# DLRM tower: transposes pipelined one tile ahead of the pairwise dots, separate PSUM banks for tile and one-hot staging, and dot-product evacuation shared by VectorE and ScalarE

A Trainium2 kernel in raw Bass, reviewed for correctness before it was run.

## The reference

~~~python
import numpy as np
import jax
import jax.numpy as jnp
def _softmax(x, axis=-1):
    return jax.nn.softmax(x, axis=axis)
def _gelu(x):
    return jax.nn.gelu(x, approximate=True)
def _silu(x):
    return jax.nn.silu(x)
def _sigmoid(x):
    return jax.nn.sigmoid(x)
def _layernorm(x, axis=-1, eps=1e-05):
    m = jnp.mean(x, axis=axis, keepdims=True)
    v = jnp.var(x, axis=axis, keepdims=True)
    return (x - m) / jnp.sqrt(v + eps)
def _scatter_add(tgt, idx, src, axis=0):
    return tgt.at[idx].add(src)
def _segment_sum(src, seg, n):
    return jax.ops.segment_sum(src, seg, n)
kernel_name = 'mk_dlrm_tower_d1_rec_r8_2e50d0'
def setup_inputs(seed: int=0):
    np.random.seed(seed)
    _w = jnp.asarray
    def _rec_inputs():
        import jax
        import jax.numpy as jnp
        _tk = jax.random.key(seed)
        dense_ctx = jax.random.normal(jax.random.fold_in(_tk, 190), (2048, 16), jnp.float32)
        ids = jnp.stack([jax.random.randint(jax.random.fold_in(_tk, 200 + f), (2048,), 0, v, jnp.int32) for f, v in enumerate([1250, 12500, 1000, 1000, 1250, 1250, 1000, 1000, 1000, 125000, 12500, 12500, 1000, 12500, 1250, 12500, 1000, 1250, 1250, 1000, 12500, 1250, 1000, 12500, 1000, 12500, 1000])], axis=1)
        tbl_0 = 0.05 * jax.random.normal(jax.random.fold_in(_tk, 500 + 0), (1250, 128), jnp.float32)
        tbl_1 = 0.05 * jax.random.normal(jax.random.fold_in(_tk, 500 + 1), (12500, 128), jnp.float32)
        tbl_2 = 0.05 * jax.random.normal(jax.random.fold_in(_tk, 500 + 2), (1000, 128), jnp.float32)
        tbl_3 = 0.05 * jax.random.normal(jax.random.fold_in(_tk, 500 + 3), (1000, 128), jnp.float32)
        tbl_4 = 0.05 * jax.random.normal(jax.random.fold_in(_tk, 500 + 4), (1250, 128), jnp.float32)
        tbl_5 = 0.05 * jax.random.normal(jax.random.fold_in(_tk, 500 + 5), (1250, 128), jnp.float32)
        tbl_6 = 0.05 * jax.random.normal(jax.random.fold_in(_tk, 500 + 6), (1000, 128), jnp.float32)
        tbl_7 = 0.05 * jax.random.normal(jax.random.fold_in(_tk, 500 + 7), (1000, 128), jnp.float32)
        tbl_8 = 0.05 * jax.random.normal(jax.random.fold_in(_tk, 500 + 8), (1000, 128), jnp.float32)
        tbl_9 = 0.05 * jax.random.normal(jax.random.fold_in(_tk, 500 + 9), (125000, 128), jnp.float32)
        tbl_10 = 0.05 * jax.random.normal(jax.random.fold_in(_tk, 500 + 10), (12500, 128), jnp.float32)
        tbl_11 = 0.05 * jax.random.normal(jax.random.fold_in(_tk, 500 + 11), (12500, 128), jnp.float32)
        tbl_12 = 0.05 * jax.random.normal(jax.random.fold_in(_tk, 500 + 12), (1000, 128), jnp.float32)
        tbl_13 = 0.05 * jax.random.normal(jax.random.fold_in(_tk, 500 + 13), (12500, 128), jnp.float32)
        tbl_14 = 0.05 * jax.random.normal(jax.random.fold_in(_tk, 500 + 14), (1250, 128), jnp.float32)
        tbl_15 = 0.05 * jax.random.normal(jax.random.fold_in(_tk, 500 + 15), (12500, 128), jnp.float32)
        tbl_16 = 0.05 * jax.random.normal(jax.random.fold_in(_tk, 500 + 16), (1000, 128), jnp.float32)
        tbl_17 = 0.05 * jax.random.normal(jax.random.fold_in(_tk, 500 + 17), (1250, 128), jnp.float32)
        tbl_18 = 0.05 * jax.random.normal(jax.random.fold_in(_tk, 500 + 18), (1250, 128), jnp.float32)
        tbl_19 = 0.05 * jax.random.normal(jax.random.fold_in(_tk, 500 + 19), (1000, 128), jnp.float32)
        tbl_20 = 0.05 * jax.random.normal(jax.random.fold_in(_tk, 500 + 20), (12500, 128), jnp.float32)
        tbl_21 = 0.05 * jax.random.normal(jax.random.fold_in(_tk, 500 + 21), (1250, 128), jnp.float32)
        tbl_22 = 0.05 * jax.random.normal(jax.random.fold_in(_tk, 500 + 22), (1000, 128), jnp.float32)
        tbl_23 = 0.05 * jax.random.normal(jax.random.fold_in(_tk, 500 + 23), (12500, 128), jnp.float32)
        tbl_24 = 0.05 * jax.random.normal(jax.random.fold_in(_tk, 500 + 24), (1000, 128), jnp.float32)
        tbl_25 = 0.05 * jax.random.normal(jax.random.fold_in(_tk, 500 + 25), (12500, 128), jnp.float32)
        tbl_26 = 0.05 * jax.random.normal(jax.random.fold_in(_tk, 500 + 26), (1000, 128), jnp.float32)
        _rk = jax.random.fold_in(_tk, 7)
        W_top1 = 0.0521996 * jax.random.normal(jax.random.fold_in(_tk, 801), (367, 512), jnp.float32)
        W_top2 = 0.0441942 * jax.random.normal(jax.random.fold_in(_tk, 802), (512, 256), jnp.float32)
        W_top3 = 0.0625 * jax.random.normal(jax.random.fold_in(_tk, 803), (256, 1), jnp.float32)
        b_top1 = jnp.zeros((512,), jnp.float32)
        b_top2 = jnp.zeros((256,), jnp.float32)
        return (dense_ctx, ids, tbl_0, tbl_1, tbl_2, tbl_3, tbl_4, tbl_5, tbl_6, tbl_7, tbl_8, tbl_9, tbl_10, tbl_11, tbl_12, tbl_13, tbl_14, tbl_15, tbl_16, tbl_17, tbl_18, tbl_19, tbl_20, tbl_21, tbl_22, tbl_23, tbl_24, tbl_25, tbl_26, W_top1, b_top1, W_top2, b_top2, W_top3)
    dense_ctx, ids, tbl_0, tbl_1, tbl_2, tbl_3, tbl_4, tbl_5, tbl_6, tbl_7, tbl_8, tbl_9, tbl_10, tbl_11, tbl_12, tbl_13, tbl_14, tbl_15, tbl_16, tbl_17, tbl_18, tbl_19, tbl_20, tbl_21, tbl_22, tbl_23, tbl_24, tbl_25, tbl_26, W_top1, b_top1, W_top2, b_top2, W_top3 = _rec_inputs()
    def _L0_rec_setup():
        import jax, jax.numpy as jnp
        import numpy as np
        def _tri_indices(num_feas):
            return np.array([i * num_feas + j for j in range(1, num_feas) for i in range(j)], dtype=np.int32)
        key = jax.random.key(seed)
        batch, num_feas, embed_dim = (2048, 27, 128)
        inputs = jax.random.normal(key, (batch, num_feas, embed_dim), dtype=jnp.float32)
        return {'inputs': inputs, 'num_feas': num_feas}
    _L0_rec_all = _L0_rec_setup()
    _L0_rec_in = {k: v for k, v in _L0_rec_all.items() if k in ()}
    del _L0_rec_all
    return {'dense_ctx': dense_ctx, 'ids': ids, 'tbl_0': tbl_0, 'tbl_1': tbl_1, 'tbl_2': tbl_2, 'tbl_3': tbl_3, 'tbl_4': tbl_4, 'tbl_5': tbl_5, 'tbl_6': tbl_6, 'tbl_7': tbl_7, 'tbl_8': tbl_8, 'tbl_9': tbl_9, 'tbl_10': tbl_10, 'tbl_11': tbl_11, 'tbl_12': tbl_12, 'tbl_13': tbl_13, 'tbl_14': tbl_14, 'tbl_15': tbl_15, 'tbl_16': tbl_16, 'tbl_17': tbl_17, 'tbl_18': tbl_18, 'tbl_19': tbl_19, 'tbl_20': tbl_20, 'tbl_21': tbl_21, 'tbl_22': tbl_22, 'tbl_23': tbl_23, 'tbl_24': tbl_24, 'tbl_25': tbl_25, 'tbl_26': tbl_26, 'W_top1': W_top1, 'b_top1': b_top1, 'W_top2': W_top2, 'b_top2': b_top2, 'W_top3': W_top3}
def reference(dense_ctx, ids, tbl_0, tbl_1, tbl_2, tbl_3, tbl_4, tbl_5, tbl_6, tbl_7, tbl_8, tbl_9, tbl_10, tbl_11, tbl_12, tbl_13, tbl_14, tbl_15, tbl_16, tbl_17, tbl_18, tbl_19, tbl_20, tbl_21, tbl_22, tbl_23, tbl_24, tbl_25, tbl_26, W_top1, b_top1, W_top2, b_top2, W_top3):
    import jax
    import jax.numpy as jnp
    def _L0_rec_ref(inputs, num_feas):
        import jax, jax.numpy as jnp
        import numpy as np
        def _tri_indices(num_feas):
            return np.array([i * num_feas + j for j in range(1, num_feas) for i in range(j)], dtype=np.int32)
        dot = jnp.einsum('bnd,bmd->bnm', inputs, inputs)
        idx = jnp.asarray(_tri_indices(num_feas))
        flat = dot.reshape(inputs.shape[0], num_feas * num_feas)
        return flat[:, idx]
    e = jnp.stack([tbl_0[ids[:, 0]], tbl_1[ids[:, 1]], tbl_2[ids[:, 2]], tbl_3[ids[:, 3]], tbl_4[ids[:, 4]], tbl_5[ids[:, 5]], tbl_6[ids[:, 6]], tbl_7[ids[:, 7]], tbl_8[ids[:, 8]], tbl_9[ids[:, 9]], tbl_10[ids[:, 10]], tbl_11[ids[:, 11]], tbl_12[ids[:, 12]], tbl_13[ids[:, 13]], tbl_14[ids[:, 14]], tbl_15[ids[:, 15]], tbl_16[ids[:, 16]], tbl_17[ids[:, 17]], tbl_18[ids[:, 18]], tbl_19[ids[:, 19]], tbl_20[ids[:, 20]], tbl_21[ids[:, 21]], tbl_22[ids[:, 22]], tbl_23[ids[:, 23]], tbl_24[ids[:, 24]], tbl_25[ids[:, 25]], tbl_26[ids[:, 26]]], axis=1)
    z = _L0_rec_ref(e, 27)
    z = z.reshape(z.shape[0], -1)
    h = jnp.concatenate([z, dense_ctx], axis=1)
    h = jnp.maximum(h @ W_top1 + b_top1, 0.0)
    h = jnp.maximum(h @ W_top2 + b_top2, 0.0)
    y = h @ W_top3
    return y
_drawn_inputs = setup_inputs
def setup_inputs(seed=0):
    import zlib
    import numpy as np
    out = dict(_drawn_inputs(seed))
    spreads = {'b_top1': (0.0, 0.1), 'b_top2': (0.0, 0.1)}
    factors = {}
    for name, (base, spread) in spreads.items():
        noise = np.random.default_rng([zlib.crc32(name.encode()), seed]).standard_normal(out[name].shape)
        drawn = base * np.exp(spread * noise) if base else spread * noise
        out[name] = jnp.asarray(drawn.astype(out[name].dtype))
    for name, factor in factors.items():
        out[name] = (out[name] * factor).astype(out[name].dtype)
    return out
~~~

## The kernel before

This version passed the check below.

~~~python
import concourse.bass as bass
from concourse import mybir
from contextlib import ExitStack
P = 128
BATCH, D = 2048, 128
FEATURES = 27
DENSE = 16
SIZES = [1250, 12500, 1000, 1000, 1250, 1250, 1000, 1000, 1000, 125000, 12500, 12500, 1000, 12500, 1250,
         12500, 1000, 1250, 1250, 1000, 12500, 1250, 1000, 12500, 1000, 12500, 1000]
ONEHOT = [2, 3, 6, 7, 8, 12, 16, 19]
GATHERED = [f for f in range(FEATURES) if f not in ONEHOT]
SLOTS = GATHERED + ONEHOT
NG, NO = len(GATHERED), len(ONEHOT)
BLK = 256
BLOCKS = BATCH // BLK
TILES = BLK // P
QUAD = 4
NQ = BLK // QUAD
PAD = P // QUAD
VOCAB = 1000
CHUNKS = 8
VP = VOCAB // CHUNKS
HALF = CHUNKS // 2
GROUPS = [range(a, min(a + 4, NG)) for a in range(0, NG, 4)]
NGR = len(GROUPS)
PAIRS_OH = NO // 2
LEAD_UNITS = PAIRS_OH
BLOCK_UNITS = TILES * NGR + PAIRS_OH
QUADS_BANK = 4
UNIT_BANKS = 2
UNIT_Q = QUADS_BANK * UNIT_BANKS
UNITS = NQ // UNIT_Q
UNITS_TILE = UNITS // TILES
SQ = FEATURES * FEATURES
H1, H2 = 512, 256
M1, M2 = H1 // P, H2 // P
MLP_STEPS = M1 + M2 + 1
STRIDE = FEATURES + 1
KMAX = 13
I_CHUNKS = [(0, 9), (9, 18), (18, 26)]
DENSE_HALF = DENSE // 2
DENSE_AT = 9 * KMAX
FAR_AT = 8 * KMAX
K_ROWS = [DENSE_AT + DENSE_HALF, DENSE_AT + DENSE_HALF, FAR_AT + 13]
def onehot_unit(v):
    return NGR + v if v < 2 else 2 * NGR + v
def tile_unit(q, last):
    return q * (NGR + (0 if last else 2))
def build(nc, ids_gather, ids_onehot, dense, tables, w1, b1, w2, b2, w3, y):
    f32, f32r, i32 = mybir.dt.float32, mybir.dt.float32r, mybir.dt.int32
    ALU = mybir.AluOpType
    ACT = mybir.ActivationFunctionType
    dots_dram = nc.dram_tensor("dots_dram", (BLOCKS, SQ, QUAD, NQ), f32).ap()
    with ExitStack() as ctx:
        def sb(name, shape, dt):
            return ctx.enter_context(nc.sbuf_tensor(name, shape, dt))
        def pb(name, shape):
            return ctx.enter_context(nc.psum_tensor(name, shape, f32))
        def sem(name):
            return ctx.enter_context(nc.semaphore(name))
        tab_hi = sb("tab_hi", [P, NO, CHUNKS, D], f32r)
        tab_lo = sb("tab_lo", [P, NO, CHUNKS, D], f32r)
        emb = sb("emb", [P, 2, BLK, PAD], f32)
        rows = sb("rows", [P, TILES, NG, D], f32)
        idx = sb("idx", [P, 2 * TILES, NG], i32)
        idb = sb("idb", [P, 4, BLK], i32)
        mask = sb("mask", [P, 2, HALF, BLK], f32r)
        dots = sb("dots", [P, 2, FEATURES, NQ], f32)
        zT = sb("zT", [P, 2, 3, BLK], f32)
        w1_sb = sb("w1_sb", [P, 3, H1], f32)
        w2_sb = sb("w2_sb", [P, M1, H2], f32)
        w3_sb = sb("w3_sb", [P, M2], f32)
        b1_sb = sb("b1_sb", [P, M1], f32)
        b2_sb = sb("b2_sb", [P, M2], f32)
        h1 = sb("h1", [P, M1, BLK], f32)
        h2 = sb("h2", [P, M2, BLK], f32)
        y_sb = sb("y_sb", [1, 2, BLK], f32)
        ident = sb("ident", [P, P], f32)
        cmp_i = sb("cmp_i", [P, CHUNKS], i32)
        cmp = sb("cmp", [P, CHUNKS], f32)
        staged = emb[0:VP, 1, :, :].rearrange("p a s -> p (a s)").rearrange(
            "p (f n) -> p f n", f=NO)
        emb_ps = pb("emb_ps", [P, 2, 512])
        dots_ps = pb("dots_ps", [P, 2, UNIT_BANKS, 512])
        mlp_ps = pb("mlp_ps", [P, 2, 512])
        table_in = [sem(f"table_in{f}") for f in range(NO)]
        idx_in = [sem(f"idx_in{k}") for k in range(2 * TILES)]
        idb_in = [sem(f"idb_in{k}") for k in range(4)]
        weights_in = sem("weights_in")
        gathered = [[sem(f"gathered{q}_{g}") for g in range(NGR)] for q in range(TILES)]
        ident_zeroed = sem("ident_zeroed")
        ident_ready = sem("ident_ready")
        cmp_iota = sem("cmp_iota")
        cmp_ready = sem("cmp_ready")
        hi_ready = sem("hi_ready")
        lo_ready = sem("lo_ready")
        pads_zero = sem("pads_zero")
        mask_ready = sem("mask_ready")
        mask_used = sem("mask_used")
        tile_full = sem("tile_full")
        emb_ps_empty = sem("emb_ps_empty")
        dots_ps_full = sem("dots_ps_full")
        dots_ps_empty = sem("dots_ps_empty")
        mlp_ps_full = sem("mlp_ps_full")
        mlp_ps_empty = sem("mlp_ps_empty")
        dots_out = [sem(f"dots_out{k}") for k in range(2)]
        z_in = [sem(f"z_in{k}") for k in range(2)]
        MLP_CREDIT, DOTS_CREDIT, Y_CREDIT = MLP_STEPS, 1, 2
        dots_stored = sem("dots_stored")
        y_stored = sem("y_stored")
        y_out = [sem(f"y_out{k}") for k in range(2)]
        block = ctx.enter_context(nc.Block())
        def unit0(b):
            return LEAD_UNITS + BLOCK_UNITS * b
        def run_blocks(engine, step):
            step(0, 0, 0)
            with engine.Fori(0, BLOCKS // 2 - 1) as pair:
                step(2 * pair + 1, 1, pair)
                step(2 * pair + 2, 0, pair + 1)
            step(BLOCKS - 1, 1, BLOCKS // 2 - 1)
        def is_int(x, v):
            return isinstance(x, int) and x == v
        @block.sync
        def _(sp):
            sp.sem_inc(dots_stored, DOTS_CREDIT)
            sp.sem_inc(y_stored, Y_CREDIT)
            def load_idx(b, parity, nth):
                for q in range(TILES):
                    k = parity * TILES + q
                    sp.dma_start(idx[:, k, :], ids_gather[:, bass.ds((b * TILES + q) * NG, NG)]
                                 ).then_inc(idx_in[k], 16)
            def load_idb(b, f):
                sp.dma_start(idb[:, f % 4, :],
                             ids_onehot[f:f + 1, bass.ds(b * BLK, BLK)].broadcast_to([P, BLK])
                             ).then_inc(idb_in[f % 4], 16)
            def store_y(b, parity):
                sp.wait_ge(mlp_ps_empty, MLP_CREDIT + MLP_STEPS * (b + 1))
                sp.dma_start(y[0:1, bass.ds(b * BLK, BLK)], y_sb[0:1, parity, :]).then_inc(y_out[parity], 16)
            load_idx(0, 0, 0)
            for f in range(4):
                load_idb(0, f)
            for f in range(NO):
                for a, z in ((0, 112), (112, VP)):
                    sp.dma_start(staged[a:z, f, :],
                                 tables[ONEHOT[f]].rearrange("(p c) d -> p (c d)", c=CHUNKS)[a:z, :]
                                 ).then_inc(table_in[f], 16)
            row = 0
            for c in range(3):
                sp.dma_start(w1_sb[0:K_ROWS[c], c, :], w1[row:row + K_ROWS[c], :]).then_inc(weights_in, 16)
                row += K_ROWS[c]
            sp.dma_start(w2_sb[:, :, :], w2.rearrange("(m p) n -> p m n", p=P)).then_inc(weights_in, 16)
            sp.dma_start(w3_sb[:, :], w3).then_inc(weights_in, 16)
            sp.dma_start(b1_sb[:, :], b1).then_inc(weights_in, 16)
            sp.dma_start(b2_sb[:, :], b2).then_inc(weights_in, 16)
            for f in range(4, NO + 4):
                sp.wait_ge(mask_ready, 2 * (f - 4) + 2)
                load_idb(f // NO, f % NO)
            def step(b, parity, nth):
                last = is_int(b, BLOCKS - 1)
                if not last:
                    if not is_int(b, 0):
                        sp.wait_ge(tile_full, TILES * NGR * b)
                    load_idx(b + 1, 1 - parity, nth)
                    for f in range(4, NO + 4):
                        sp.wait_ge(mask_ready, 2 * (NO * (b + 1) + f - 4) + 2)
                        load_idb(b + 1 + f // NO, f % NO)
                if not is_int(b, 0):
                    store_y(b - 1, 1 - parity)
                sp.wait_ge(dots_ps_empty, UNITS * b + UNITS)
                square = dots_dram[bass.ds(b, 1), :, :, :].rearrange(
                    "o (i j) s g -> (o i) j s g", j=FEATURES)
                for s in range(QUAD):
                    sp.dma_start(square[:, :, s, :], dots[PAD * s:PAD * s + FEATURES, parity, :, :]
                                 ).then_inc(dots_out[parity], 16)
                if not is_int(b, 0):
                    sp.wait_ge(mlp_ps_empty, MLP_STEPS * b)
                sp.wait_ge(dots_out[parity], 16 * QUAD * (nth + 1))
                sp.sem_inc(dots_stored, 1)
                if not is_int(b, 0):
                    sp.wait_ge(y_out[1 - parity], 16 * (nth + (1 if parity == 1 else 0)))
                    sp.sem_inc(y_stored, 1)
                flat = dots_dram[bass.ds(b, 1), 0:STRIDE * 26, :, :].rearrange(
                    "o (i c) s g -> (o i) c (s g)", c=STRIDE)
                for c, (a, z) in enumerate(I_CHUNKS):
                    sp.dma_start(zT[0:(z - a) * KMAX, parity, c, :], flat[a:z, 1:KMAX + 1, :]
                                 ).then_inc(z_in[parity], 16)
                sp.dma_start(zT[FAR_AT:FAR_AT + 13, parity, 2, :], flat[0:13, KMAX + 1, :]
                             ).then_inc(z_in[parity], 16)
                for c in range(2):
                    sp.dma_start(zT[DENSE_AT:DENSE_AT + DENSE_HALF, parity, c, :],
                                 dense[c * DENSE_HALF:(c + 1) * DENSE_HALF, bass.ds(b * BLK, BLK)]
                                 ).then_inc(z_in[parity], 16)
            run_blocks(sp, step)
            store_y(BLOCKS - 1, 1)
            for k in range(2):
                sp.wait_ge(y_out[k], 16 * (BLOCKS // 2))
            for k in range(4):
                sp.wait_ge(idb_in[k], 16 * (2 * BLOCKS + 1))
        @block.gpsimd
        def _(pool):
            nc.gpsimd.iota(cmp_i[:, :], pattern=[[1, CHUNKS]], base=0, channel_multiplier=CHUNKS
                           ).then_inc(cmp_iota, 1)
            nc.gpsimd.memset(ident[:, :], 0.0).then_inc(ident_zeroed, 1)
            pool.wait_ge(ident_zeroed, 1)
            nc.gpsimd.affine_select(out=ident[:, :], in_=ident[:, :], compare_op=ALU.not_equal, fill=1.0,
                                    base=0, pattern=[[-1, P]], channel_multiplier=1).then_inc(ident_ready, 1)
            groups_read = pool.alloc_register("groups_read")
            idx_count = [pool.alloc_register(f"idx_count{k}") for k in range(2)]
            for reg in [groups_read] + idx_count:
                pool.reg_mov(reg, 0)
            def step(b, parity, nth):
                pool.reg_add(idx_count[parity], idx_count[parity], 16)
                for q in range(TILES):
                    k = parity * TILES + q
                    for g, group in enumerate(GROUPS):
                        if not is_int(b, 0):
                            pool.reg_add(groups_read, groups_read, 1)
                        pool.wait_ge(ident_ready, 1)
                        if g == 0:
                            pool.wait_ge(idx_in[k], idx_count[parity])
                        if not is_int(b, 0):
                            pool.wait_ge(tile_full, groups_read)
                        for r in group:
                            nc.gpsimd.indirect_dma_start(
                                rows[:, q, r, :], None, tables[GATHERED[r]][:, :],
                                bass.IndirectOffsetOnAxis(idx[:, k, r:r + 1], 0)).then_inc(gathered[q][g], 16)
            run_blocks(pool, step)
        @block.scalar
        def _(act):
            act.sem_inc(mlp_ps_empty, MLP_CREDIT)
            for f in range(NO):
                act.wait_ge(table_in[f], 32)
                nc.scalar.copy(tab_hi[0:VP, f, :, :], staged[:, f, :].rearrange("p (c d) -> p c d", c=CHUNKS)
                               ).then_inc(hi_ready, 1)
            def empty_onehot(b, offset, v, parity):
                act.wait_ge(mask_used, 2 * (NO * b + 2 * v + 2))
                nc.scalar.copy(emb[:, parity, :, NG + 2 * v:NG + 2 * v + 2],
                               emb_ps[:, offset % 2, :].rearrange("p (k b) -> p b k", k=2)
                               ).then_inc(emb_ps_empty, 1)
            def empty_tile(b, parity, q, last):
                for g, group in enumerate(GROUPS):
                    offset = tile_unit(q, last) + g
                    act.wait_ge(tile_full, TILES * NGR * b + NGR * q + g + 1)
                    k = len(group)
                    nc.scalar.copy(emb[:, parity, q * P:(q + 1) * P, group[0]:group[0] + k],
                                   emb_ps[:, offset % 2, 0:k * P].rearrange("p (k b) -> p b k", k=k)
                                   ).then_inc(emb_ps_empty, 1)
            def relu(b, m):
                act.wait_ge(mlp_ps_full, MLP_STEPS * b + m // 2 * 2 + 2)
                if m < M1:
                    out, bias, at = h1[:, m, :], b1_sb[:, m:m + 1], m
                else:
                    out, bias, at = h2[:, m - M1, :], b2_sb[:, m - M1:m - M1 + 1], m - M1
                nc.scalar.activation(out, mlp_ps[:, at // 2, at % 2 * BLK:(at % 2 + 1) * BLK], ACT.Relu,
                                     bias=bias).then_inc(mlp_ps_empty, 1)
            def empty_y(b, parity):
                act.wait_ge(mlp_ps_full, MLP_STEPS * b + MLP_STEPS)
                nc.scalar.copy(y_sb[0:1, parity, :].rearrange("p (g s) -> p g s", s=QUAD),
                               mlp_ps[0:1, 1, 0:BLK].rearrange("p (s g) -> p g s", s=QUAD)
                               ).then_inc(mlp_ps_empty, 1)
            for v in range(PAIRS_OH):
                empty_onehot(0, v, v, 0)
            act.wait_ge(weights_in, 16 * 7)
            act.wait_ge(pads_zero, 1)
            def step(b, parity, nth):
                first, last = is_int(b, 0), is_int(b, BLOCKS - 1)
                empty_tile(b, parity, 0, last)
                if not last:
                    empty_onehot(b + 1, onehot_unit(0), 0, 1 - parity)
                if not last:
                    empty_onehot(b + 1, onehot_unit(1), 1, 1 - parity)
                if not first:
                    for m in range(M1):
                        relu(b - 1, m)
                empty_tile(b, parity, 1, last)
                if not first:
                    for m in range(M1, M1 + M2):
                        relu(b - 1, m)
                if not last:
                    empty_onehot(b + 1, onehot_unit(2), 2, 1 - parity)
                if not first:
                    act.wait_ge(y_stored, b)
                    empty_y(b - 1, 1 - parity)
                if not last:
                    empty_onehot(b + 1, onehot_unit(3), 3, 1 - parity)
            run_blocks(act, step)
            for m in range(M1 + M2):
                relu(BLOCKS - 1, m)
            act.wait_ge(y_stored, BLOCKS)
            empty_y(BLOCKS - 1, 1)
        @block.vector
        def _(dve):
            nc.vector.memset(emb[:, 0, :, FEATURES:PAD], 0.0)
            dve.wait_ge(cmp_iota, 1)
            nc.vector.tensor_copy(cmp[:, :], cmp_i[:, :]).then_inc(cmp_ready, 1)
            dve.wait_ge(cmp_ready, 1)
            def masks(b, f, ids_before):
                dve.wait_ge(idb_in[f % 4], 16 * (ids_before + 1))
                for h in range(2):
                    n = 2 * (NO * b + f) + h
                    if not (isinstance(n, int) and n < 2):
                        dve.wait_ge(mask_used, n - 1)
                    for c in range(HALF):
                        at = h * HALF + c
                        made = nc.vector.tensor_scalar(mask[0:VP, h, c, :], idb[0:VP, f % 4, :],
                                                       cmp[0:VP, at:at + 1], None, ALU.is_equal)
                    made.then_inc(mask_ready, 1)
            for f in range(NO):
                dve.wait_ge(hi_ready, f + 1)
                nc.vector.tensor_tensor(
                    tab_lo[0:VP, f, :, :].rearrange("p c d -> p (c d)"), staged[:, f, :],
                    tab_hi[0:VP, f, :, :].rearrange("p c d -> p (c d)").bitcast(f32),
                    ALU.subtract).then_inc(lo_ready, 1)
                masks(0, f, f // 4)
            dve.wait_ge(lo_ready, NO)
            nc.vector.memset(emb[:, 1, :, FEATURES:PAD], 0.0).then_inc(pads_zero, 1)
            def step(b, parity, nth):
                last = is_int(b, BLOCKS - 1)
                if not is_int(b, 0):
                    dve.wait_ge(dots_stored, b)
                for u in range(UNITS):
                    if not last:
                        masks(b + 1, u, (b + 1) * (NO // 4) + u // 4)
                    dve.wait_ge(dots_ps_full, UNITS * b + u + 1)
                    for s in range(QUAD):
                        a, z = PAD * s, PAD * s + FEATURES
                        src = dots_ps[a:z, u % 2, :, 0:QUADS_BANK * QUAD * FEATURES].rearrange(
                            "p a (c t j) -> p a c t j", c=QUADS_BANK, t=QUAD)[:, :, :, s, :]
                        dst = dots[a:z, parity, :, u * UNIT_Q:(u + 1) * UNIT_Q].rearrange(
                            "p j (a c) -> p a c j", a=UNIT_BANKS)
                        taken = nc.vector.tensor_copy(dst, src)
                    taken.then_inc(dots_ps_empty, 1)
            run_blocks(dve, step)
        @block.tensor
        def _(pe):
            def onehot(b, f, n, offset):
                if f % 2 == 0 and not (isinstance(n, int) and n < 2):
                    pe.wait_ge(emb_ps_empty, n - 1)
                out = emb_ps[:, offset % 2, f % 2 * BLK:(f % 2 + 1) * BLK]
                for h in range(2):
                    pe.wait_ge(mask_ready, 2 * (NO * b + f) + h + 1)
                    for c in range(HALF):
                        at = h * HALF + c
                        nc.tensor.matmul(out, tab_hi[0:VP, f, at, :], mask[0:VP, h, c, :],
                                         start=(at == 0), stop=False)
                        done = nc.tensor.matmul(out, tab_lo[0:VP, f, at, :], mask[0:VP, h, c, :],
                                                start=False, stop=(at == CHUNKS - 1))
                    done.then_inc(mask_used, 1)
            def tile(b, q, nth, last):
                for g, group in enumerate(GROUPS):
                    offset = tile_unit(q, last) + g
                    pe.wait_ge(emb_ps_empty, unit0(b) + offset - 1)
                    pe.wait_ge(gathered[q][g], 16 * len(group) * (b + 1))
                    for i, r in enumerate(group):
                        done = nc.tensor.transpose(emb_ps[:, offset % 2, i * P:(i + 1) * P], rows[:, q, r, :],
                                                   ident[:, :])
                    done.then_inc(tile_full, 1)
            def dot_unit(b, parity, u):
                n = UNITS * b + u
                if not (isinstance(n, int) and n < 2):
                    pe.wait_ge(dots_ps_empty, n - 1)
                for i in range(UNIT_Q):
                    at = (u * UNIT_Q + i) * QUAD
                    col = i % QUADS_BANK * QUAD * FEATURES
                    done = nc.tensor.matmul(
                        dots_ps[:, u % 2, i // QUADS_BANK, col:col + QUAD * FEATURES].rearrange(
                            "p (t j) -> p t j", t=QUAD),
                        emb[:, parity, at:at + QUAD, :], emb[:, parity, at:at + QUAD, 0:FEATURES],
                        start=True, stop=True)
                done.then_inc(dots_ps_full, 1)
            def layer1(b, parity, nth):
                pe.wait_ge(z_in[parity], 16 * 6 * (nth + 1))
                pe.wait_ge(mlp_ps_empty, MLP_CREDIT + MLP_STEPS * b)
                for m in range(M1):
                    for c in range(3):
                        done = nc.tensor.matmul(mlp_ps[:, m // 2, m % 2 * BLK:(m % 2 + 1) * BLK],
                                                w1_sb[0:K_ROWS[c], c, m * P:(m + 1) * P],
                                                zT[0:K_ROWS[c], parity, c, :], start=(c == 0), stop=(c == 2))
                    done.then_inc(mlp_ps_full, 1)
            def layer2(b):
                pe.wait_ge(mlp_ps_empty, MLP_CREDIT + MLP_STEPS * b + M1)
                for m in range(M2):
                    for c in range(M1):
                        done = nc.tensor.matmul(mlp_ps[:, 0, m * BLK:(m + 1) * BLK],
                                                w2_sb[:, c, m * P:(m + 1) * P], h1[:, c, :],
                                                start=(c == 0), stop=(c == M1 - 1))
                    done.then_inc(mlp_ps_full, 1)
            def layer3(b):
                pe.wait_ge(mlp_ps_empty, MLP_CREDIT + MLP_STEPS * b + M1 + M2)
                for c in range(M2):
                    done = nc.tensor.matmul(mlp_ps[0:1, 1, 0:BLK], w3_sb[:, c:c + 1], h2[:, c, :],
                                            start=(c == 0), stop=(c == M2 - 1))
                done.then_inc(mlp_ps_full, 1)
            for f in range(NO):
                pe.wait_ge(lo_ready, f + 1)
                onehot(0, f, f // 2, f // 2)
            pe.wait_ge(ident_ready, 1)
            pe.wait_ge(weights_in, 16 * 7)
            pe.wait_ge(pads_zero, 1)
            def step(b, parity, nth):
                first, last = is_int(b, 0), is_int(b, BLOCKS - 1)
                for q in range(TILES):
                    tile(b, q, nth, last)
                    pe.wait_ge(emb_ps_empty, unit0(b) + tile_unit(q, last) + NGR)
                    for i in range(UNITS_TILE):
                        u = q * UNITS_TILE + i
                        dot_unit(b, parity, u)
                        if not last:
                            v = u // 2
                            onehot(b + 1, u, unit0(b) + onehot_unit(v), onehot_unit(v))
                        if not first:
                            if u == 3:
                                layer1(b - 1, 1 - parity, nth - (1 if parity == 0 else 0))
                            if u == 4:
                                layer2(b - 1)
                            if u == 5:
                                layer3(b - 1)
            run_blocks(pe, step)
            layer1(BLOCKS - 1, 1, BLOCKS // 2 - 1)
            layer2(BLOCKS - 1)
            layer3(BLOCKS - 1)
def pair_column(a, c):
    i, j = min(a, c), max(a, c)
    return j * (j - 1) // 2 + i
def layer1_rows():
    pairs = FEATURES * (FEATURES - 1) // 2
    def pair(row):
        return pair_column(SLOTS[row // FEATURES], SLOTS[row % FEATURES])
    order = []
    for c, (a, z) in enumerate(I_CHUNKS):
        order += [pair(STRIDE * i + k) for i in range(a, z) for k in range(1, KMAX + 1)]
        if c < 2:
            order += [pairs + c * DENSE_HALF + i for i in range(DENSE_HALF)]
    order += [pair(STRIDE * i + KMAX + 1) for i in range(13)]
    return order
def kernel(**inputs):
    import numpy as _np
    import concourse.bacc as _bacc
    from concourse import mybir as _mybir
    from concourse.bass_utils import run_bass_kernel_spmd as _run
    nc = _bacc.Bacc("TRN2", target_bir_lowering=False, num_devices=1)
    ids = _np.asarray(inputs["ids"])
    arrays = {
        "ids_gather": ids.reshape(BATCH // P, P, FEATURES)[:, :, GATHERED].transpose(1, 0, 2).reshape(P, -1),
        "ids_onehot": _np.concatenate([ids[:, ONEHOT].T, ids[:BLK, ONEHOT].T], axis=1),
        "dense": _np.asarray(inputs["dense_ctx"]).reshape(BLOCKS, NQ, QUAD, DENSE).transpose(
            3, 0, 2, 1).reshape(DENSE, BATCH),
        "w1": _np.asarray(inputs["W_top1"])[layer1_rows(), :],
        "b1": _np.asarray(inputs["b_top1"]).reshape(M1, P).T,
        "w2": _np.asarray(inputs["W_top2"]),
        "b2": _np.asarray(inputs["b_top2"]).reshape(M2, P).T,
        "w3": _np.asarray(inputs["W_top3"]).reshape(M2, P).T,
    }
    for f in range(FEATURES):
        arrays[f"tbl_{f}"] = _np.asarray(inputs[f"tbl_{f}"])
    arrays = {k: _np.ascontiguousarray(v) for k, v in arrays.items()}
    aps = {k: nc.dram_tensor(k, v.shape, _mybir.dt.from_np(v.dtype), kind="ExternalInput").ap()
           for k, v in arrays.items()}
    y = nc.dram_tensor("y", (1, BATCH), _mybir.dt.float32, kind="ExternalOutput").ap()
    build(nc, aps["ids_gather"], aps["ids_onehot"], aps["dense"], [aps[f"tbl_{f}"] for f in range(FEATURES)],
          aps["w1"], aps["b1"], aps["w2"], aps["b2"], aps["w3"], y)
    r = _run(nc, [arrays], core_ids=[0])
    return r.results[0]["y"].reshape(BATCH, 1)
~~~

## The change

The change keeps TensorE busy by transposing the next 128-sample tile one feature group at a time between dot units, instead of transposing a whole tile up front. The two alternating staging banks become one bank for gathered-tile transposes and one for one-hot lookups, each with its own full/empty counting. Evacuation of the dot banks is divided: VectorE copies samples 0 and 1 of each quad and ScalarE copies samples 2 and 3, each with its own empty semaphore. The Pool registers now start at the first value to wait for and advance after use.

~~~diff
--- before.py
+++ after.py
@@ -23,10 +23,8 @@
 HALF = CHUNKS // 2
 GROUPS = [range(a, min(a + 4, NG)) for a in range(0, NG, 4)]
 NGR = len(GROUPS)
 PAIRS_OH = NO // 2
-LEAD_UNITS = PAIRS_OH
-BLOCK_UNITS = TILES * NGR + PAIRS_OH
 QUADS_BANK = 4
 UNIT_BANKS = 2
 UNIT_Q = QUADS_BANK * UNIT_BANKS
 UNITS = NQ // UNIT_Q
@@ -41,12 +39,9 @@
 DENSE_HALF = DENSE // 2
 DENSE_AT = 9 * KMAX
 FAR_AT = 8 * KMAX
 K_ROWS = [DENSE_AT + DENSE_HALF, DENSE_AT + DENSE_HALF, FAR_AT + 13]
-def onehot_unit(v):
-    return NGR + v if v < 2 else 2 * NGR + v
-def tile_unit(q, last):
-    return q * (NGR + (0 if last else 2))
+assert NGR == UNITS_TILE + 1
 def build(nc, ids_gather, ids_onehot, dense, tables, w1, b1, w2, b2, w3, y):
     f32, f32r, i32 = mybir.dt.float32, mybir.dt.float32r, mybir.dt.int32
     ALU = mybir.AluOpType
     ACT = mybir.ActivationFunctionType
@@ -79,9 +74,10 @@
         cmp_i = sb("cmp_i", [P, CHUNKS], i32)
         cmp = sb("cmp", [P, CHUNKS], f32)
         staged = emb[0:VP, 1, :, :].rearrange("p a s -> p (a s)").rearrange(
             "p (f n) -> p f n", f=NO)
-        emb_ps = pb("emb_ps", [P, 2, 512])
+        tile_ps = pb("tile_ps", [P, 512])
+        onehot_ps = pb("onehot_ps", [P, 512])
         dots_ps = pb("dots_ps", [P, 2, UNIT_BANKS, 512])
         mlp_ps = pb("mlp_ps", [P, 2, 512])
         table_in = [sem(f"table_in{f}") for f in range(NO)]
         idx_in = [sem(f"idx_in{k}") for k in range(2 * TILES)]
@@ -96,12 +92,14 @@
         lo_ready = sem("lo_ready")
         pads_zero = sem("pads_zero")
         mask_ready = sem("mask_ready")
         mask_used = sem("mask_used")
-        tile_full = sem("tile_full")
-        emb_ps_empty = sem("emb_ps_empty")
+        tile_ps_full = sem("tile_ps_full")
+        tile_ps_empty = sem("tile_ps_empty")
+        onehot_ps_empty = sem("onehot_ps_empty")
         dots_ps_full = sem("dots_ps_full")
-        dots_ps_empty = sem("dots_ps_empty")
+        dots_ps_empty_v = sem("dots_ps_empty_v")
+        dots_ps_empty_s = sem("dots_ps_empty_s")
         mlp_ps_full = sem("mlp_ps_full")
         mlp_ps_empty = sem("mlp_ps_empty")
         dots_out = [sem(f"dots_out{k}") for k in range(2)]
         z_in = [sem(f"z_in{k}") for k in range(2)]
@@ -109,16 +107,24 @@
         dots_stored = sem("dots_stored")
         y_stored = sem("y_stored")
         y_out = [sem(f"y_out{k}") for k in range(2)]
         block = ctx.enter_context(nc.Block())
-        def unit0(b):
-            return LEAD_UNITS + BLOCK_UNITS * b
         def run_blocks(engine, step):
             step(0, 0, 0)
             with engine.Fori(0, BLOCKS // 2 - 1) as pair:
                 step(2 * pair + 1, 1, pair)
                 step(2 * pair + 2, 0, pair + 1)
             step(BLOCKS - 1, 1, BLOCKS // 2 - 1)
+        def empty_dots(copy, engine, b, parity, u, samples, empty):
+            engine.wait_ge(dots_ps_full, UNITS * b + u + 1)
+            for s in samples:
+                a, z = PAD * s, PAD * s + FEATURES
+                src = dots_ps[a:z, u % 2, :, 0:QUADS_BANK * QUAD * FEATURES].rearrange(
+                    "p a (c t j) -> p a c t j", c=QUADS_BANK, t=QUAD)[:, :, :, s, :]
+                dst = dots[a:z, parity, :, u * UNIT_Q:(u + 1) * UNIT_Q].rearrange(
+                    "p j (a c) -> p a c j", a=UNIT_BANKS)
+                taken = copy(dst, src)
+            taken.then_inc(empty, 1)
         def is_int(x, v):
             return isinstance(x, int) and x == v
         @block.sync
         def _(sp):
@@ -158,16 +164,17 @@
             def step(b, parity, nth):
                 last = is_int(b, BLOCKS - 1)
                 if not last:
                     if not is_int(b, 0):
-                        sp.wait_ge(tile_full, TILES * NGR * b)
+                        sp.wait_ge(tile_ps_full, TILES * NGR * b)
                     load_idx(b + 1, 1 - parity, nth)
                     for f in range(4, NO + 4):
                         sp.wait_ge(mask_ready, 2 * (NO * (b + 1) + f - 4) + 2)
                         load_idb(b + 1 + f // NO, f % NO)
                 if not is_int(b, 0):
                     store_y(b - 1, 1 - parity)
-                sp.wait_ge(dots_ps_empty, UNITS * b + UNITS)
+                sp.wait_ge(dots_ps_empty_v, UNITS * b + UNITS)
+                sp.wait_ge(dots_ps_empty_s, UNITS * b + UNITS)
                 square = dots_dram[bass.ds(b, 1), :, :, :].rearrange(
                     "o (i j) s g -> (o i) j s g", j=FEATURES)
                 for s in range(QUAD):
                     sp.dma_start(square[:, :, s, :], dots[PAD * s:PAD * s + FEATURES, parity, :, :]
@@ -205,47 +212,44 @@
             nc.gpsimd.affine_select(out=ident[:, :], in_=ident[:, :], compare_op=ALU.not_equal, fill=1.0,
                                     base=0, pattern=[[-1, P]], channel_multiplier=1).then_inc(ident_ready, 1)
             groups_read = pool.alloc_register("groups_read")
             idx_count = [pool.alloc_register(f"idx_count{k}") for k in range(2)]
-            for reg in [groups_read] + idx_count:
-                pool.reg_mov(reg, 0)
+            pool.reg_mov(groups_read, 1)
+            for reg in idx_count:
+                pool.reg_mov(reg, 16)
             def step(b, parity, nth):
-                pool.reg_add(idx_count[parity], idx_count[parity], 16)
                 for q in range(TILES):
                     k = parity * TILES + q
                     for g, group in enumerate(GROUPS):
-                        if not is_int(b, 0):
-                            pool.reg_add(groups_read, groups_read, 1)
                         pool.wait_ge(ident_ready, 1)
                         if g == 0:
                             pool.wait_ge(idx_in[k], idx_count[parity])
                         if not is_int(b, 0):
-                            pool.wait_ge(tile_full, groups_read)
+                            pool.wait_ge(tile_ps_full, groups_read)
+                            pool.reg_add(groups_read, groups_read, 1)
                         for r in group:
                             nc.gpsimd.indirect_dma_start(
                                 rows[:, q, r, :], None, tables[GATHERED[r]][:, :],
                                 bass.IndirectOffsetOnAxis(idx[:, k, r:r + 1], 0)).then_inc(gathered[q][g], 16)
+                pool.reg_add(idx_count[parity], idx_count[parity], 16)
             run_blocks(pool, step)
         @block.scalar
         def _(act):
             act.sem_inc(mlp_ps_empty, MLP_CREDIT)
             for f in range(NO):
                 act.wait_ge(table_in[f], 32)
                 nc.scalar.copy(tab_hi[0:VP, f, :, :], staged[:, f, :].rearrange("p (c d) -> p c d", c=CHUNKS)
                                ).then_inc(hi_ready, 1)
-            def empty_onehot(b, offset, v, parity):
+            def empty_onehot(b, parity, v):
                 act.wait_ge(mask_used, 2 * (NO * b + 2 * v + 2))
                 nc.scalar.copy(emb[:, parity, :, NG + 2 * v:NG + 2 * v + 2],
-                               emb_ps[:, offset % 2, :].rearrange("p (k b) -> p b k", k=2)
-                               ).then_inc(emb_ps_empty, 1)
-            def empty_tile(b, parity, q, last):
-                for g, group in enumerate(GROUPS):
-                    offset = tile_unit(q, last) + g
-                    act.wait_ge(tile_full, TILES * NGR * b + NGR * q + g + 1)
-                    k = len(group)
-                    nc.scalar.copy(emb[:, parity, q * P:(q + 1) * P, group[0]:group[0] + k],
-                                   emb_ps[:, offset % 2, 0:k * P].rearrange("p (k b) -> p b k", k=k)
-                                   ).then_inc(emb_ps_empty, 1)
+                               onehot_ps[:, :].rearrange("p (k b) -> p b k", k=2)).then_inc(onehot_ps_empty, 1)
+            def empty_group(b, parity, q, g):
+                act.wait_ge(tile_ps_full, NGR * (TILES * b + q) + g + 1)
+                k = len(GROUPS[g])
+                nc.scalar.copy(emb[:, parity, q * P:(q + 1) * P, GROUPS[g][0]:GROUPS[g][0] + k],
+                               tile_ps[:, 0:k * P].rearrange("p (k b) -> p b k", k=k)
+                               ).then_inc(tile_ps_empty, 1)
             def relu(b, m):
                 act.wait_ge(mlp_ps_full, MLP_STEPS * b + m // 2 * 2 + 2)
                 if m < M1:
                     out, bias, at = h1[:, m, :], b1_sb[:, m:m + 1], m
@@ -258,32 +262,40 @@
                 nc.scalar.copy(y_sb[0:1, parity, :].rearrange("p (g s) -> p g s", s=QUAD),
                                mlp_ps[0:1, 1, 0:BLK].rearrange("p (s g) -> p g s", s=QUAD)
                                ).then_inc(mlp_ps_empty, 1)
             for v in range(PAIRS_OH):
-                empty_onehot(0, v, v, 0)
+                empty_onehot(0, 0, v)
+            for g in range(NGR):
+                empty_group(0, 0, 0, g)
             act.wait_ge(weights_in, 16 * 7)
             act.wait_ge(pads_zero, 1)
             def step(b, parity, nth):
                 first, last = is_int(b, 0), is_int(b, BLOCKS - 1)
-                empty_tile(b, parity, 0, last)
-                if not last:
-                    empty_onehot(b + 1, onehot_unit(0), 0, 1 - parity)
-                if not last:
-                    empty_onehot(b + 1, onehot_unit(1), 1, 1 - parity)
-                if not first:
-                    for m in range(M1):
-                        relu(b - 1, m)
-                empty_tile(b, parity, 1, last)
-                if not first:
-                    for m in range(M1, M1 + M2):
-                        relu(b - 1, m)
-                if not last:
-                    empty_onehot(b + 1, onehot_unit(2), 2, 1 - parity)
-                if not first:
-                    act.wait_ge(y_stored, b)
-                    empty_y(b - 1, 1 - parity)
-                if not last:
-                    empty_onehot(b + 1, onehot_unit(3), 3, 1 - parity)
+                act.wait_ge(dots_stored, b)
+                for u in range(UNITS):
+                    q, i = u // UNITS_TILE, u % UNITS_TILE
+                    empty_dots(nc.scalar.copy, act, b, parity, u, (2, 3), dots_ps_empty_s)
+                    if q == 0:
+                        empty_group(b, parity, 1, i)
+                    elif not last:
+                        empty_group(b + 1, 1 - parity, 0, i)
+                    if not last and u % 2 == 1:
+                        empty_onehot(b + 1, 1 - parity, u // 2)
+                    if i == UNITS_TILE - 1:
+                        if q == 0:
+                            empty_group(b, parity, 1, NGR - 1)
+                        elif not last:
+                            empty_group(b + 1, 1 - parity, 0, NGR - 1)
+                    if not first:
+                        if u == 3:
+                            for m in range(M1):
+                                relu(b - 1, m)
+                        if u == 4:
+                            for m in range(M1, M1 + M2):
+                                relu(b - 1, m)
+                        if u == 5:
+                            act.wait_ge(y_stored, b)
+                            empty_y(b - 1, 1 - parity)
             run_blocks(act, step)
             for m in range(M1 + M2):
                 relu(BLOCKS - 1, m)
             act.wait_ge(y_stored, BLOCKS)
@@ -315,29 +327,20 @@
             dve.wait_ge(lo_ready, NO)
             nc.vector.memset(emb[:, 1, :, FEATURES:PAD], 0.0).then_inc(pads_zero, 1)
             def step(b, parity, nth):
                 last = is_int(b, BLOCKS - 1)
-                if not is_int(b, 0):
-                    dve.wait_ge(dots_stored, b)
+                dve.wait_ge(dots_stored, b)
                 for u in range(UNITS):
                     if not last:
                         masks(b + 1, u, (b + 1) * (NO // 4) + u // 4)
-                    dve.wait_ge(dots_ps_full, UNITS * b + u + 1)
-                    for s in range(QUAD):
-                        a, z = PAD * s, PAD * s + FEATURES
-                        src = dots_ps[a:z, u % 2, :, 0:QUADS_BANK * QUAD * FEATURES].rearrange(
-                            "p a (c t j) -> p a c t j", c=QUADS_BANK, t=QUAD)[:, :, :, s, :]
-                        dst = dots[a:z, parity, :, u * UNIT_Q:(u + 1) * UNIT_Q].rearrange(
-                            "p j (a c) -> p a c j", a=UNIT_BANKS)
-                        taken = nc.vector.tensor_copy(dst, src)
-                    taken.then_inc(dots_ps_empty, 1)
+                    empty_dots(nc.vector.tensor_copy, dve, b, parity, u, (0, 1), dots_ps_empty_v)
             run_blocks(dve, step)
         @block.tensor
         def _(pe):
-            def onehot(b, f, n, offset):
-                if f % 2 == 0 and not (isinstance(n, int) and n < 2):
-                    pe.wait_ge(emb_ps_empty, n - 1)
-                out = emb_ps[:, offset % 2, f % 2 * BLK:(f % 2 + 1) * BLK]
+            def onehot(b, f):
+                if f % 2 == 0 and not (is_int(b, 0) and f == 0):
+                    pe.wait_ge(onehot_ps_empty, PAIRS_OH * b + f // 2)
+                out = onehot_ps[:, f % 2 * BLK:(f % 2 + 1) * BLK]
                 for h in range(2):
                     pe.wait_ge(mask_ready, 2 * (NO * b + f) + h + 1)
                     for c in range(HALF):
                         at = h * HALF + c
@@ -345,21 +348,21 @@
                                          start=(at == 0), stop=False)
                         done = nc.tensor.matmul(out, tab_lo[0:VP, f, at, :], mask[0:VP, h, c, :],
                                                 start=False, stop=(at == CHUNKS - 1))
                     done.then_inc(mask_used, 1)
-            def tile(b, q, nth, last):
-                for g, group in enumerate(GROUPS):
-                    offset = tile_unit(q, last) + g
-                    pe.wait_ge(emb_ps_empty, unit0(b) + offset - 1)
-                    pe.wait_ge(gathered[q][g], 16 * len(group) * (b + 1))
-                    for i, r in enumerate(group):
-                        done = nc.tensor.transpose(emb_ps[:, offset % 2, i * P:(i + 1) * P], rows[:, q, r, :],
-                                                   ident[:, :])
-                    done.then_inc(tile_full, 1)
+            def tile_group(b, q, g):
+                n = NGR * (TILES * b + q) + g
+                if not is_int(n, 0):
+                    pe.wait_ge(tile_ps_empty, n)
+                pe.wait_ge(gathered[q][g], 16 * len(GROUPS[g]) * (b + 1))
+                for i, r in enumerate(GROUPS[g]):
+                    done = nc.tensor.transpose(tile_ps[:, i * P:(i + 1) * P], rows[:, q, r, :], ident[:, :])
+                done.then_inc(tile_ps_full, 1)
             def dot_unit(b, parity, u):
                 n = UNITS * b + u
                 if not (isinstance(n, int) and n < 2):
-                    pe.wait_ge(dots_ps_empty, n - 1)
+                    pe.wait_ge(dots_ps_empty_v, n - 1)
+                    pe.wait_ge(dots_ps_empty_s, n - 1)
                 for i in range(UNIT_Q):
                     at = (u * UNIT_Q + i) * QUAD
                     col = i % QUADS_BANK * QUAD * FEATURES
                     done = nc.tensor.matmul(
@@ -392,30 +395,39 @@
                                             start=(c == 0), stop=(c == M2 - 1))
                 done.then_inc(mlp_ps_full, 1)
             for f in range(NO):
                 pe.wait_ge(lo_ready, f + 1)
-                onehot(0, f, f // 2, f // 2)
+                onehot(0, f)
             pe.wait_ge(ident_ready, 1)
+            for g in range(NGR):
+                tile_group(0, 0, g)
             pe.wait_ge(weights_in, 16 * 7)
             pe.wait_ge(pads_zero, 1)
             def step(b, parity, nth):
                 first, last = is_int(b, 0), is_int(b, BLOCKS - 1)
-                for q in range(TILES):
-                    tile(b, q, nth, last)
-                    pe.wait_ge(emb_ps_empty, unit0(b) + tile_unit(q, last) + NGR)
-                    for i in range(UNITS_TILE):
-                        u = q * UNITS_TILE + i
-                        dot_unit(b, parity, u)
-                        if not last:
-                            v = u // 2
-                            onehot(b + 1, u, unit0(b) + onehot_unit(v), onehot_unit(v))
-                        if not first:
-                            if u == 3:
-                                layer1(b - 1, 1 - parity, nth - (1 if parity == 0 else 0))
-                            if u == 4:
-                                layer2(b - 1)
-                            if u == 5:
-                                layer3(b - 1)
+                def next_tile_group(q, g):
+                    if q == 0:
+                        tile_group(b, 1, g)
+                    elif not last:
+                        tile_group(b + 1, 0, g)
+                for u in range(UNITS):
+                    q, i = u // UNITS_TILE, u % UNITS_TILE
+                    if i == 0:
+                        pe.wait_ge(tile_ps_empty, NGR * (TILES * b + q + 1))
+                        pe.wait_ge(onehot_ps_empty, PAIRS_OH * (b + 1))
+                    dot_unit(b, parity, u)
+                    next_tile_group(q, i)
+                    if not last:
+                        onehot(b + 1, u)
+                    if i == UNITS_TILE - 1:
+                        next_tile_group(q, NGR - 1)
+                    if not first:
+                        if u == 3:
+                            layer1(b - 1, 1 - parity, nth - (1 if parity == 0 else 0))
+                        if u == 4:
+                            layer2(b - 1)
+                        if u == 5:
+                            layer3(b - 1)
             run_blocks(pe, step)
             layer1(BLOCKS - 1, 1, BLOCKS // 2 - 1)
             layer2(BLOCKS - 1)
             layer3(BLOCKS - 1)
~~~

## The check

The check is the build for the chip, then a run in the instruction-level simulator with its race detector on. The run must end, and the outputs must be finite and agree with the reference within bounds. The ways it can end:

A. it passes
B. a data race: two accesses to the same memory (SBUF, PSUM or DRAM) that nothing orders, a PSUM bank conflict among them
C. a semaphore race: a wait that different increments can meet, or an increment or clear that is not ordered with a wait and can change what the wait sees
D. deadlock or hang: instructions wait on each other for ever, whether the build finds the cycle, the simulator stops, or the run times out
E. NaN or inf turns up in an output or on the way
F. wrong values: finite, but they differ from the reference by more than the check allows
G. a read of memory that was never written or still holds another tile's data, or an access out of bounds
H. the build refuses the kernel: no space, an operand or instruction that the hardware rules do not allow, or a check of the builder such as low-precision accumulation
I. the chip stops the program with an error

## The review, before the run

Constants: BLOCKS=8, UNITS=8, UNITS_TILE=4, NGR=5, PAIRS_OH=4. The new assert holds (5 == 4+1). PSUM is 1+1+4+2 = 8 banks, exactly full.

**tile_ps.** PE writes it and ACT reads it. `tile_group` numbers groups `n = NGR * (TILES * b + q) + g` and waits `tile_ps_empty >= n`, so the one bank is always drained first. PE issues (0,0,0..4) in the lead. In step b it issues (b,1,0..4) during u=0..3, then (b+1,0,0..4) during u=4..7, with the fifth group at `i == UNITS_TILE - 1`. ACT's `empty_group` calls follow that order. Both sides total 80, and the last step's wait at u=4 is 5·(14+2)=80. Safe.

**onehot_ps.** An even feature waits `PAIRS_OH * b + f // 2`. Block 1, feature 0 waits for 4, the lead's four copies. ACT waits `mask_used` for the odd feature of the pair before copying. The total is 4+7·4=32, matching the last `PAIRS_OH * (b + 1)`. Accumulation groups in the bank never interleave. Safe.

**emb.** While q=0 dots read samples 0–127 of the current parity, ACT fills samples 128–255; the bytes are disjoint. Block b+1 goes to the other parity, last read by dots of b-1. ACT has already waited `dots_ps_full` for all of those. PE waits on both empties at `i == 0`. Lead copies touch parity 0 only, so `staged` (parity 1) is untouched until `pads_zero`. Pads, columns 27–31, are never overwritten.

**dots_ps.** This is the place that deserves the least trust. VectorE and ScalarE now read the same bank with nothing ordering them. VectorE takes partitions 0–26 and 32–58; ScalarE takes 64–90 and 96–122. The Trainium skill's "PSUM — Partial Sum Buffer" page says different 32-partition quadrants of one bank may be accessed together, and that read-read collides only within a quadrant. The split respects this. A detector that keyed on the bank alone would object. PE reuses a half only after both `dots_ps_empty_v` and `dots_ps_empty_s` reach n-1, so unit n-2 is drained by both.

**dots in SBUF.** The writers use disjoint partitions. SP waits both counters at 8b+8 before storing. Both writers wait `dots_stored >= b`; with one credit, that means block b-2 is stored. At b=0 this is a wait for 0, which is trivially met.

**Deadlock hunt.** At u=3, PE runs dot 3, group 3, one-hot 3, group 4, then `layer1(b-1)`. ACT runs dots 3, group 3, one-hot pair 1, group 4, then the four ReLUs. Dot 4 needs only copies ACT makes before those ReLUs. `layer2` at u=4 needs the u=3 ReLUs; `layer3` at u=5 needs the u=4 ones. `layer1` needs SP step b-1, which depends only on work of step b-1 or earlier. `load_idx(b+1)` waits for 10b groups, all finished in step b-1, so gathers for the q=1 half's prefetch can arrive. One-hot features 0–3 of b+1 use indices loaded in SP step b-1; features 4–7 are loaded in step b before `store_y`. No cycle.

**Pool registers.** The first guarded wait is `groups_read`=1, then one more per group up to 70 at block 7; each protects exactly the row group being overwritten. `idx_count` is 16 for blocks 0 and 1, then 32, and so on. This equals the old sequence.

**Rows, masks, MLP banks, zT, y_sb.** The thresholds are unchanged apart from renames, and the moved ACT work stays after its producers.

**Operands.** The ScalarE copy has three free dimensions plus partitions, starting at 64 and 96, fp32 to fp32. VectorE used the same patterns before. Copying is exact, so numerics do not change. All columns 0–431 and all 128 partitions are written by the matmuls before they are read.

Chances: A 83%, B 7%, C 2%, D 3%, E 0.5%, F 1%, G 1%, H 2%, I 0.5%.

Forecast: A

## The result

The version passed the check.

## An earlier try

An earlier version of this change failed with a data race:

~~~text
RaceCondition: Single-core race (core 0)
WRITE(idx) without proper synchronization with prior op READ(idx) that updates gathered0_0 to 144, but this WRITE only waited on gathered0_0 >= 128. The current op is SDMA packets on HWDGE queue of SP (qSPDynamicHW) engines 0,1,2,3,4,5,6,7,8,9,10,11,12,13,14,15 (#57 on engine 0).
Prior Instruction I-841 :  PL DMACopy out=[dt.float32@rows_set:[[4864, 128], [1, 128]]] in=[dt.float32@tbl_0_set:[[128, 1250], [1, 128]], dt.int32@idx_set:[[76, 128], [1, 1]], R[Pool_last_index_839]] queue=qPoolDynamic mode=Copy oob_is_err=True cce_op=AluOpType.bypass single_packet=False ant_dge_precooked=False  update:S[gathered0_0]+=16
Current Instruction I-151 :  SP DMACopy out=[dt.int32@idx_set:[[76, 128], [1, 19]], R64[SP_bcreg0_lo:SP_bcreg0_hi]] in=[dt.int32@ids_gather_set:R[SP_tmp_149][[304, 128], [1, 19]], R64[SP_bcreg0_lo:SP_bcreg0_hi]] queue=qSPDynamicHW mode=Copy oob_is_err=True cce_op=AluOpType.bypass single_packet=False ant_dge_precooked=True  update:S[idx_in0]+=16
~~~

From that version to this one:

~~~diff
--- before.py
+++ after.py
@@ -230,6 +230,7 @@
                             nc.gpsimd.indirect_dma_start(
                                 rows[:, q, r, :], None, tables[GATHERED[r]][:, :],
                                 bass.IndirectOffsetOnAxis(idx[:, k, r:r + 1], 0)).then_inc(gathered[q][g], 16)
+                pool.reg_add(idx_count[parity], idx_count[parity], 16)
             run_blocks(pool, step)
         @block.scalar
         def _(act):
~~~

## Why

**The index wait on Pool.** This is the place the runs decide. Pool's gathers of one parity read `idx[:, k, r:r + 1]`, and SP refills the same slot every second block. The refill is ordered behind the previous readers by `sp.wait_ge(tile_ps_full, TILES * NGR * b)`. The gather is ordered behind its own refill by `pool.wait_ge(idx_in[k], idx_count[parity])`.

The register now starts at 16, so it must grow after each use: 16, 32, 48, 64 for blocks 0, 2, 4, 6 of slot 0. The earlier try lacked only `pool.reg_add(idx_count[parity], idx_count[parity], 16)` at the end of the step. The wait stayed at 16, which block 0's load had already met.

The report can be counted out. Group 0 has four gathers per block, so `gathered0_0` grows by 64 a block. The value 144 is the first gather of block 2, from `tbl_0`. The refill had seen 128: SP's step 0 waits for all eight dot units of block 0, and before the last of them PE ran `tile_group(1, 0, 0)`, which waits for 128.

So the racing write is `load_idx(2, ...)`, and the racing read is block 2's own gather, free to run before its indices were loaded. Its wait on `tile_ps_full`, at 11, is met by that same `tile_group(1, 0, 0)` in step 0, while the refill is issued only in SP's step 1. With the line restored, the wait is 32 and the gather follows the load.

**`groups_read`.** It starts at 1 and is added to after the wait. Block 1's first gather waits for 1, the transpose of group 0 of block 0; block 7's last waits for 70. Each wait names the transpose that last read those rows.

**The shared dot banks.** VectorE copies samples 0 and 1 and ScalarE copies 2 and 3, starting at partitions 0 and 32 against 64 and 96. Nothing orders the two reads. They are legal because each sample lies in its own 32-partition quadrant; the Trainium skill's PSUM page puts the limit at bank and quadrant. A split by columns within a bank would have put both engines in one quadrant of that bank (not run). PE reuses a half only after `pe.wait_ge(dots_ps_empty_v, n - 1)` and `pe.wait_ge(dots_ps_empty_s, n - 1)`; without the second, PE could overwrite what ScalarE still reads (not run).

**The single staging banks.** `pe.wait_ge(tile_ps_empty, n)` makes group n wait for all n earlier copies, and `pe.wait_ge(onehot_ps_empty, PAIRS_OH * b + f // 2)` does the same for pairs. Both engines walk the groups in one order. The lead copies `empty_group(0, 0, 0, g)` matter here. Without them, PE in its lead would wait at group 1 for a copy, while ScalarE would go on to its first `empty_dots` and wait for a dot unit that PE issues only after its lead (not run).

**The output slot `dots`.** Both copiers now wait `dots_stored` at b, and SP waits for both empty counters before it stores.

The evidence does not show whether the earlier try would also have given wrong values, since the race is the only thing reported. It also shows no timing.

## On a chip

The simulator pass does not show VectorE and ScalarE actually reading one dot bank at the same time on silicon; the Trainium skill's "PSUM — Partial Sum Buffer" page reports that accesses to different quadrants of one bank ran clean on trn2, and the code keeps to different quadrants. Whether the new schedule is faster on a chip is shown by nothing above.

## The review in hindsight

The forecast was right. Its closing step at the riskiest counter was the line "`idx_count` is 16 for blocks 0 and 1, then 32, and so on. This equals the old sequence." That is the property whose absence broke the earlier try, and it was checked by values rather than by the look of the code.

The review named the dot banks as the place deserving least trust. It closed that doubt properly, with partition ranges set against the quadrant rule and PE's wait on both empty counters.

The check of the registers was right but short. The register rewrite moved both the starting value and the place of the addition, and the review gave it three sentences. It did not say what a lost increment would allow, namely a gather for block 2 reading the slot before `load_idx(2, ...)` filled it. The deadlock walk held: every wait it listed points to work issued earlier.

## What to carry to other kernels

When a running wait threshold changes from "add, then wait" to "start at the first value, then add after use", write out its values for every trip and check that each counter kept its own increment. A threshold that stops growing need not hang: the wait is met by an old load, and the reader can run ahead of the data it needs. When two engines drain one PSUM bank together, check that they stay in different 32-partition quadrants and that the writer waits for both.
